# A change to a kernel

A Trainium2 kernel in raw Bass. Each change is traced through the code before it is run; then its result is given, and at the end why.

## The inputs

From the reference program:

~~~python
kernel_name = 'mk_xattn_ffn_d1_seqx_r4_7ac368'
~~~

The reference program's inputs, by name, type and shape:

~~~text
x: float32 [16, 256, 256]
ctx_1024: float32 [16, 256, 256]
mask_1x1xSxS2_ik0: int32 [1, 1, 256, 256]
L0_xattn_Wq_w: float32 [256, 256]
L0_xattn_Wq_b: float32 [256]
L0_xattn_Wk_w: float32 [256, 256]
L0_xattn_Wk_b: float32 [256]
L0_xattn_Wv_w: float32 [256, 256]
L0_xattn_Wv_b: float32 [256]
L0_xattn_Wo_w: float32 [256, 256]
L0_xattn_Wo_b: float32 [256]
L0_ffn_gate_w: float32 [8, 256]
L0_ffn_experts_gate_up: float32 [8, 704, 256]
L0_ffn_experts_down: float32 [8, 256, 352]
L0_ffn_shared_gate_w: float32 [704, 256]
L0_ffn_shared_up_w: float32 [704, 256]
L0_ffn_shared_down_w: float32 [256, 704]
L0_ffn_shared_expert_gate_w: float32 [1, 256]
~~~

## The kernel

This version passes the check below. Parts that the changes do not touch are left out, as marked.

~~~python
import concourse.bass as bass
from concourse import mybir
from contextlib import ExitStack
FP32 = mybir.dt.float32
FP16 = mybir.dt.float16
BF16 = mybir.dt.bfloat16
INT32 = mybir.dt.int32
UINT32 = mybir.dt.uint32
ALU = mybir.AluOpType
ACT = mybir.ActivationFunctionType
AX = mybir.AxisListType
P = 128
D = 256
NB = 16
# ... lines 15 to 26 left out
IC = [128, 128, 96]
FW = 2 * DC * INTER + len(IC) * D
NC = len(IC)
SHARED = 2 * INTER
TAIL = SHARED - 5 * P
SUP = [(0, 2 * NC), (DC * 2 * NC * P + NC * D, 2 * NC - 1)]
# ... lines 33 to 35 left out
ROWS = 48
EPS = 1e-5
MASKED = 2.0 ** 30
SCALE = DK ** -0.5
BLK = 512
NBLK = TOK // BLK
BT = BLK // P
# ... lines 43 to 50 left out
STEPS = [(blk, e) for blk in range(NBLK) for e in range(2)]
SW = 2 * 2 * FW
TERMS = ((0, 0), (1, 0), (0, 1))
def merged(n, c):
    return n % 2 == 1 and c == NC - 1
def ups(n, c):
    return (2 * NC - 1) * (n // 2) + NC * (n % 2) + c + 1
class Routing:
    pass
def block_kernel(nc, x, ctx, mask, w_in, bias_in, w_o, ffn_in, gate_in, ident_in, consts_in, tri_in, out, qk_scratch,
                 m_scratch, den_scratch, hT_dram, sw_dram, expert_rows, sorted_out):
    with ExitStack() as life:
        sb = lambda stack, n, s, t: stack.enter_context(nc.sbuf_tensor(n, s, t))
        sem = lambda n: life.enter_context(nc.semaphore(n))
# ... lines 65 to 68 left out
        moe = Routing()
        moe.identh = sb(life, "identh", [P, P], FP16)
        moe.neghalf = sb(life, "neghalf", [P, TT], FP32)
        moe.gh = sb(life, "gh", [P, DC, NG], FP16)
        moe.gl = sb(life, "gl", [P, DC, NG], FP16)
        moe.sc = sb(life, "sc", [P, TT, NE], FP32)
        moe.ex = sb(life, "ex", [P, TT, NE], FP32)
        moe.gate = sb(life, "gate", [P, TT], FP32)
        moe.top = sb(life, "top", [P, TT], FP32)
        moe.tot = sb(life, "tot", [P, TT], FP32)
        moe.best = sb(life, "best", [P, NT, NE], FP32)
        moe.which = sb(life, "which", [P, TT, NE], UINT32)
        moe.sel = sb(life, "sel", [P, 2, TT, NE], FP16)
        moe.chosen = sb(life, "chosen", [P, TOPK, TT, NE], FP32)
        moe.tri = sb(life, "tri", [P, 2 * P], FP16)
        moe.table = sb(life, "table", [P, 2 * NE], FP32)
        moe.base, moe.ids = moe.table[:, 0:NE], moe.table[:, NE:2 * NE]
        moe.place = sb(life, "place", [P, TT, NE], FP32)
        moe.pick = sb(life, "pick", [P, TOPK, TT, NE], FP32)
        moe.slotf = sb(life, "slotf_b", [P, TOPK, TT], FP32)
        moe.slot = sb(life, "slot", [P, TOPK, NT], UINT32)
        moe.hrow = [sb(life, f"hrow{i}", [P, TT, 2 * D], FP16) for i in range(3)]
        moe.s_sc = [sem(f"s_sc{i}") for i in range(3)]
        moe.s_slot = sem("s_slot")
        moe.wshared = sb(life, "wshared", [P, NT], FP32)
        moe.s_ex = sem("s_ex")
        moe.arena = sb(life, "arena", [P, SW + P], FP16)
        moe.sw = moe.arena[:, 0:SW].rearrange("p (l w) -> p l w", l=2)
        moe.qk = [sb(life, f"qk{i}", [P, 2, NP * SEQ], FP16) for i in range(2)]
        moe.kv2 = sb(life, "kv2", [P, NP * SEQ + 2 * TT * H * (DK + 1)], FP16)
        moe.q2 = sb(life, "q2", [P, NP * SEQ], FP16)
        moe.vx = [sb(life, f"vx{i}", [P, TT * H * (DK + 1)], FP32) for i in range(2)]
        moe.maskq = sb(life, "maskq", [P, 2, TT, SEQ], BF16)
        moe.awl = sb(life, "awl", [P, 3 * DC * D], FP16)
        moe.hl0 = sb(life, "hl0", [P, 3 * BLK], FP16)
        moe.xn = sb(life, "xn", [P, TT, D], FP32)
        moe.expo = [sb(life, f"p{i}", [P, 4, SEQ], FP32) for i in range(4)]
        moe.ps_st = [life.enter_context(nc.psum_tensor(f"ps_st{i}", [P, 4 * SEQ], FP32)) for i in range(2)]
        moe.ps_o = life.enter_context(nc.psum_tensor("ps_o", [P, HG * SEQ], FP32))
        moe.ps_m = [life.enter_context(nc.psum_tensor(f"ps_m{i}", [P, 2 * SEQ], FP32)) for i in range(2)]
        moe.hT = [h.rearrange("p (b l c t) -> p b l c t", b=2, l=2, c=DC) for h in (moe.qk[1][:, 0, :], moe.q2[:, :])]
        moe.hf = [moe.qk[1][:, 1, 2 * BLK * i:2 * BLK * (i + 1)].bitcast(FP32) for i in range(2)]
        moe.gs = [moe.maskq[:, :, :, :].rearrange("p a t k -> p (a t k)").bitcast(FP32), moe.vx[1][:, 0:BLK]]
        three = lambda h: h.rearrange("p (c t) -> p c t", c=3)
        moe.hh = [three(moe.awl[:, :]), three(moe.kv2[:, 0:3 * BLK])]
        moe.hl = [three(moe.hl0[:, :]), three(moe.kv2[:, 3 * BLK:6 * BLK])]
        moe.ps_g = [p[:, 0:BLK] for p in moe.ps_st]
        moe.ps_u = [p[:, BLK:2 * BLK] for p in moe.ps_st]
        moe.ps_d = [moe.ps_o[:, 0:2 * D], moe.ps_o[:, 2 * D:4 * D], moe.ps_m[0][:, :], moe.ps_m[1][:, :]]
        moe.f_w = [sem(f"f_w{i}") for i in range(4)]
        moe.f_ht = [sem(f"f_ht{i}") for i in range(2)]
        moe.f_gd = sem("f_gd"); moe.f_ud = sem("f_ud"); moe.f_si = sem("f_si"); moe.f_hf = sem("f_hf")
        moe.f_hh = sem("f_hh"); moe.f_hl = sem("f_hl"); moe.f_dn = sem("f_dn"); moe.f_acc = sem("f_acc")
        moe.f_gg = sem("f_gg")
        moe.f_c = sem("f_c"); moe.f_after = sem("f_after")
# ... lines 124 to 130 left out
        moe.carve = carve
        moe.consts = carve(2 * NE + NT + NTILE + 1, FP32)
        moe.lane = moe.consts[:, 2 * NE + NT + NTILE:]
        moe.zero_row = carve(2 * D, FP16)
        moe.after = carve(NE, INT32)
        moe.s_sel = sem("s_sel")
        moe.block = life.enter_context(nc.Block())
# ... lines 138 to 140 left out
def attention(nc, sb, sem, xr, fwh, fwl, ident, moe, x, ctx, mask, w_in, bias_in, w_o, ffn_in, gate_in, ident_in,
# ... lines 142 to 144 left out
    with ExitStack() as here:
        t = lambda n, s, d: sb(here, n, s, d)
        WA = 3 * DC * D + HG * D
        STAGE = FW // 2
# ... lines 149 to 198 left out
        hn = xn
# ... lines 200 to 222 left out
        s_s = sem("s_s"); s_mx = sem("s_mx"); s_mt = sem("s_mt"); s_nm = sem("s_nm"); s_mw = sem("s_mw")
        s_mr = [sem(f"s_mr{i}") for i in range(3)]
        s_st = sem("s_st"); s_e = sem("s_e"); s_pv = sem("s_pv")
        s_oc = sem("s_oc"); s_dw = sem("s_dw"); s_dr = sem("s_dr")
# ... lines 227 to 236 left out
        order = ["mask", "any"]
        slots = {"mt": 0, "rt": 0, "xt": 1, "ct": 2, "q": 3, "k": 4, "v": 5, "ht": 6, "o": 7, "hn": 2, "rh": 3, "lo": 4, "tw": 7,
                 "ex": 1, "route": 5}
# ... lines 240 to 249 stand in the diff
        when = {(kind, b): 8 * (b + lag[kind]) + slots[kind] for kind in slots for b in range(NB)}
        when.update(tail)
        RING = ("mt", "rt", "xt", "ct", "q", "k", "v", "ht", "o", "rk")
        def uses(i, u):
            return [(kind, b) for kind in RING for b in range(NB + 1) if when.get((kind, b)) == 8 * i + u]
# ... lines 255 to 261 left out
        moe.s_free = s_free
        moe.ring_uses = [len(order) - len(order) // 2, len(order) // 2]
        moe.s_th, moe.s_pv, moe.s_st, moe.s_tw = s_th, s_pv, s_st, s_tw
# ... lines 265 to 267 left out
        def units(i, u):
            g = 8 * i + u
            found = []
            for late in (LAG_S, LAG_T, LAG_V):
                found.append(divmod(g - late, 8) if 0 <= g - late < 8 * NB else None)
            return found
        pair, before = {}, {}
# ... lines 275 to 284 left out
        def wait_pair(eng, k):
            if before[k]:
                eng.wait_ge(s_mx if before[k][0] == "S" else s_e, before[k][1] + 1)
# ... lines 288 to 301 left out
        def sums_out(eng, b):
            eng.wait_ge(s_oc, b + 1)
# ... lines 304 to 328 left out
        LAST_T = 8 * NB - 1 + LAG_T
        paired = min(NC * p[1] + p[2] for g, p in filler.items() if p[0] == "up" and g > LAST_T)
        side = lambda k: 0 if k < paired else k % 2
        earlier = lambda k: k - 1 if k < paired else k - 2 if k - 2 >= paired or side(k) == 0 and k - 1 >= paired else \
            paired - 1 if side(k) == 0 else None
        def filled(i, u):
            return filler.get(8 * i + u)
        def down_to(n, j):
            return (ps_st[0] if n < 2 else ps_o)[:, j * D:(j + 1) * D]
        def taken(i, u, kind):
            found = filler.get(8 * i + u - 1)
            return found[1:] if found and found[0] == kind else None
        behind_down, behind_up, last_up, last_down = {}, {}, None, None
        for piece in queue:
# ... lines 343 to 348 left out
        ps_g, ps_u, ps_d = moe.ps_g, moe.ps_u, moe.ps_d
        gs, hf, f_hi, f_lo = moe.gs, moe.hf, moe.hh, moe.hl
        block = moe.block
        @block.sync
        def _(eng):
# ... lines 354 to 388 left out
            for i in range(ITER):
# ... lines 390 to 400 left out
                if i < NB:
# ... lines 402 to 409 left out
                    if i >= 3:
                        eng.wait_ge(s_st, 8 * (i - 2))
# ... lines 412 to 420 left out
                if i == NB:
# ... lines 422 to 429 left out
                    for j in range(14):
                        eng.wait_ge(s_st, 8 * (NB - 2) - 3 + j // 2)
# ... lines 432 to 435 left out
                if i == NB + 1:
                    for j in range(14, 2 * FW // CHUNK):
                        shared_weights(eng, moe, sw_dram, j)
                    eng.wait_ge(s_st, 8 * (NB - 1))
                    eng.wait_ge(s_tw, 16 * 4)
                    shared_rows(eng, moe, hT_dram, 1)
            for b in range(NB - LATE, NB):
                sums_out(eng, b)
                sums_in(eng, b)
                shares_out(eng, b)
                shares_in(eng, b)
                blk = b - NB + LATE + 2
                eng.wait_ge(s_tw, 32 * (blk + 1))
                shared_rows(eng, moe, hT_dram, blk)
                if b == NB - LATE:
                    eng.wait_ge(s_st, 8 * NB)
                    eng.dma_start(moe.consts, consts_in).then_inc(moe.f_c, 16)
            eng.wait_ge(s_pv, 4 * NB)
        @block.gpsimd
        def _(eng):
            chain = [0]
# ... lines 457 to 462 left out
            def power(b):
# ... lines 464 to 466 left out
                link(eng.tensor_scalar(ve[b % 2][:, :], mv[b % 2][:, :, 1], EPS, None, ALU.add))
# ... lines 468 to 473 left out
            eng.tensor_tensor(awl[:, 0:WV], aw32[:, 0:WV], awh[:, 0:WV], ALU.subtract).then_inc(s_awl, 1)
# ... lines 475 to 480 left out
            eng.tensor_tensor(awl[:, WV:WO], wv32[:, :], awh[:, WV:WO], ALU.subtract).then_inc(s_awl, 1)
            eng.wait_ge(s_wo, 16)
            link(eng.tensor_copy(woh[:, :], aw32[:, 0:HG * D]))
            eng.tensor_tensor(wol[:, :], aw32[:, 0:HG * D], woh[:, :], ALU.subtract).then_inc(s_awl, 1)
            def split_half(j):
                e, part = halves[j]
                pieces = [slice(n * STAGE // 4, (n + 1) * STAGE // 4) for n in range(4)]
                hi, lo = (w[:, place(e), part * STAGE:(part + 1) * STAGE] for w in (fwh, fwl))
# ... lines 489 to 498 left out
            for i in range(ITER):
# ... lines 500 to 502 left out
                if 0 <= b < NB:
# ... lines 504 to 506 left out
                    link(eng.tensor_scalar(fve[:, :], fmv[b % 2][:, :, 1], EPS, None, ALU.add))
                    eng.tensor_tensor(frstd[b % 2][:, :], fve[:, :], neghalf[:, :], ALU.pow).then_inc(s_pow2, 1)
                b = i - 4
                if 0 <= b < NB - LATE:
                    eng.wait_ge(s_rr, 64 * (b + 1))
                    eng.wait_ge(s_oc, b + 1)
                    for g in range(HG):
                        cols = slice(g * SEQ, (g + 1) * SEQ)
                        last = eng.tensor_tensor(o32[:, cols], o32[:, cols], rb[:, cols], ALU.mult)
                    last.then_inc(s_n, 1)
                    eng.wait_ge(s_onh, b + 1)
                    for g in range(HG):
                        last = eng.tensor_tensor(onl[:, g, :], o32[:, g * SEQ:(g + 1) * SEQ], onh[:, g, :], ALU.subtract)
# ... lines 520 to 527 left out
                        split_half(j)
            for b in range(ITER - 7, NB):
                eng.wait_ge(s_rh, b + 1)
                eng.wait_ge(s_rl, b + 1)
# ... lines 532 to 537 stand in the diff
            eng.wait_ge(s_ones, 1)
            eng.activation(bhl[0:1, :], b32[0:1, :], ACT.Copy).then_inc(s_bh, 1)
            eng.activation(bh2[32:33, :], b32[32:33, :], ACT.Copy).then_inc(s_bh, 1)
            eng.wait_ge(s_id, 16)
            eng.activation(identb[:, :], ident[:, :], ACT.Copy).then_inc(s_idb, 1)
            eng.activation(identh[:, :], ident[:, :], ACT.Copy).then_inc(s_idb, 1)
            eng.wait_ge(s_mbT, 1)
            eng.activation(mb_k[:, :, :], bank("mask")[:, :].rearrange("p (t q) -> p t q", t=TT), ACT.Copy).then_inc(s_mbk, 1)
            eng.wait_ge(s_anyb, 1)
            eng.activation(anyr[:, :], bank("any")[:, 0:SEQ], ACT.Copy).then_inc(s_any33, 1)
            eng.wait_ge(s_mbk, 1)
            eng.wait_ge(s_any33, 1)
            eng.nop().then_inc(s_free[0], 1)
# ... lines 551 to 556 stand in the diff
                        eng.wait_ge(s_small, 64)
                        eng.activation(gh[:, :, :], g32[:, :, :], ACT.Copy).then_inc(s_gh, 1)
                    for kind, b in uses(i, u):
                        if kind == "ht":
# ... lines 561 to 564 left out
                            eng.activation(hT[:, :, :, :].rearrange("p l c t -> p (l c t)"),
                                           bank((kind, b))[:, :].bitcast(FP16), ACT.Copy).then_inc(s_th, 1)
                            eng.wait_ge(s_th, b + 1)
                            eng.nop().then_inc(free((kind, b)), 1)
                        elif kind == "mt":
# ... lines 570 to 572 left out
                            eng.activation(nm[:, :], bank((kind, b))[0:H, 0:SEQ], ACT.Copy, scale=-1.0).then_inc(s_nm, 1)
                            eng.wait_ge(s_nm, b + 1)
                            eng.nop().then_inc(free((kind, b)), 1)
                        elif kind in ("xt", "ct"):
                            s_in, dst, s_out, s_used = (s_xt, xT[0], s_xh, s_q) if kind == "xt" else (s_ct, cT[0], s_ch, s_v)
# ... lines 578 to 580 left out
                            eng.activation(dst[:, :], bank((kind, b))[:, :], ACT.Copy).then_inc(s_out, 1)
                        elif kind in ("q", "k"):
                            s_in, dst, s_out, s_used = (s_q, qhl, s_qh, s_qw) if kind == "q" else (s_k, khl, s_kh, s_kw)
# ... lines 584 to 586 left out
                            eng.activation(dst[:, 0, :, :], bank((kind, b))[:, :].rearrange("p (h t) -> p h t", h=2),
                                           ACT.Copy).then_inc(s_out, 1)
                        elif kind == "v":
# ... lines 590 to 592 left out
                            if b >= 3:
                                eng.wait_ge(s_pv, 4 * (b - 2))
# ... lines 595 to 602 left out
                    if st:
                        n = 8 * st[0] + st[1]
                        eng.wait_ge(s_st, n + 1)
                        if n >= 4:
                            eng.wait_ge(s_pv, (n - 4) // 2 + 1)
                        if n == 3:
                            eng.wait_ge(s_gl, 1)
                        eng.activation(expo[n % 4][:, :, :], ps_st[pair["T", n]][:, :].rearrange("p (h q) -> p h q", h=4), ACT.Exp,
                                       scale=SCALE).then_inc(s_e, 1)
                    piece = taken(i, u, "up")
                    if piece:
                        n, c = piece
                        k = NC * n + c
                        rows = slice(P - TAIL, P) if merged(n, c) else slice(0, P)
                        eng.wait_ge(moe.f_hf, k + 1)
                        if n >= 2:
                            eng.wait_ge(moe.f_dn, 2 * (n - 1))
                        else:
                            eng.wait_ge(s_st, 8 * (NB - 1)) if n else eng.wait_ge(s_v, NB)
                        eng.activation(f_hi[n % 2][rows, c, :], hf[k % 2][rows, :], ACT.Copy).then_inc(moe.f_hh, 1)
                    if pv and pv[1] == 7:
                        b = pv[0]
                        eng.wait_ge(s_pv, 4 * b + 4)
                        if b:
                            eng.wait_ge(s_onl, b)
                        eng.activation(o32[:, :], ps_o[:, :], ACT.Copy).then_inc(s_oc, 1)
                    for b in now("rh", i, u):
# ... lines 630 to 633 left out
                        eng.activation(hrow[b % 3][:, :, 0:D], hn[:, :, :], ACT.Copy).then_inc(s_rh, 1)
                    for b in now("tw", i, u):
                        eng.dma_start(hT_dram[b, :, :], hT[:, :, :, :].rearrange("p l c t -> p (l c t)"))\
                            .then_inc(s_tw, 16)
                    for b in now("ex", i, u):
                        eng.wait_ge(s_sub, b + 1)
                        exponentials(eng, moe, b)
                    for b, step in dividing(i, u):
                        if step == 0 and b < NB - LATE:
                            sums_out(eng, b)
                        elif step == 1 and b < NB - LATE:
                            sums_in(eng, b)
                        elif step == 3 and b < NB - LATE:
                            shares_out(eng, b)
                        elif step == 4 and b < NB - LATE:
                            shares_in(eng, b)
                        elif step == (6 if b < NB - LATE else 7):
                            eng.wait_ge(s_n, b + 1)
                            if b:
# ... lines 653 to 675 stand in the diff
        def _(eng):
            chain = [0]
            def link(ins):
                chain[0] += 1
# ... lines 680 to 692 left out
            def normalise(b):
                eng.wait_ge(s_pow, b + 1)
                link(eng.tensor_tensor(rsa[:, :], rstd[b % 2][:, :], anyq[:, :], ALU.mult))
                if b:
                    eng.wait_ge(s_xt, b)
                if b >= 6:
                    eng.wait_ge(s_rl, b - 5)
                for tt in range(TT):
                    last = eng.tensor_scalar(xn[:, tt, :], xr[:, TT * b + tt, :], mv[b % 2][:, tt, 0:1],
# ... lines 702 to 707 stand in the diff
                    if j % 2 == 0:
                        eng.wait_ge(moe.f_dn, 2 * n + j // 2 + 1)
                    if j == 0 and n:
                        eng.wait_ge(moe.f_acc, 2 * n)
                    tile = xr[:, BT * blk + j, :]
                    src = down_to(n, j)
                    last = eng.scalar_tensor_tensor(tile, src, moe.wshared[:, BT * blk + j:BT * blk + j + 1], tile,
                                                    ALU.mult, ALU.add)
                    if j % 2:
                        last.then_inc(moe.f_acc, 1)
# ... lines 718 to 724 left out
            link(eng.tensor_scalar(nz[:, :, :], nz[:, :, :], 1.0, MASKED, ALU.subtract, ALU.mult))
            for tt in range(TT):
                last = eng.tensor_scalar(nz[:, tt, :], nz[:, tt, :], anyq[:, tt:tt + 1], None, ALU.mult)
            last.then_inc(s_mbf, 1)
            eng.wait_ge(s_mbf, 1)
            eng.tensor_copy(mb_q[:, :, :], nz[:, :, :]).then_inc(s_mbq, 1)
            eng.wait_ge(s_bh, 2)
# ... lines 732 to 757 stand in the diff
                        qt, hg = divmod(n, HG)
                        eng.wait_ge(s_s, 8 * b + n + 1)
                        if n == 0 and b >= 2:
                            eng.wait_ge(s_mt, b - 1)
                        eng.tensor_reduce(mx[b % 2][:, qt, :].rearrange("p (h g j) -> p h g j", h=2, g=HG)[:, :, hg, :],
                                          ps_st[pair["S", 8 * b + n]][:, :].rearrange("p (h j k) -> p h j k", h=2, j=2),
                                          axis=AX.X, op=ALU.max).then_inc(s_mx, 1)
# ... lines 765 to 770 left out
                    if i == 1 and u == 0:
                        eng.wait_ge(s_gh, 1)
                        eng.tensor_tensor(gl[:, :, :], g32[:, :, :], gh[:, :, :], ALU.subtract).then_inc(s_gl, 1)
                    for kind, b in uses(i, u):
                        if kind == "o":
                            eng.wait_ge(s_o, b + 1)
                            tiles = xr[:, TT * b:TT * b + TT, :]
                            eng.tensor_tensor(tiles, bank((kind, b))[:, :].rearrange("p (t d) -> p t d", t=TT), tiles,
                                              ALU.add).then_inc(s_res, 1)
# ... lines 780 to 808 left out
                        elif kind in ("xt", "ct"):
                            s_in, (hi, lo), s_out, s_used = (s_xh, xT, s_xl, s_q) if kind == "xt" else (s_ch, cT, s_cl, s_v)
                            eng.wait_ge(s_in, b + 1)
                            eng.tensor_tensor(lo[:, :], bank((kind, b))[:, :], hi[:, :], ALU.subtract).then_inc(s_out, 1)
                            eng.wait_ge(s_out, b + 1)
                            eng.nop().then_inc(free((kind, b)), 1)
                        elif kind in ("q", "k"):
                            s_in, hl, s_out = (s_qh, qhl, s_ql) if kind == "q" else (s_kh, khl, s_kl)
                            eng.wait_ge(s_in, b + 1)
                            eng.tensor_tensor(hl[:, 1, :, :], bank((kind, b))[:, :].rearrange("p (h t) -> p h t", h=2),
                                              hl[:, 0, :, :], ALU.subtract).then_inc(s_out, 1)
                            eng.wait_ge(s_out, b + 1)
                            eng.nop().then_inc(free((kind, b)), 1)
                    for b in now("hn", i, u):
# ... lines 823 to 827 left out
                        for tt in range(TT):
                            last = eng.tensor_scalar(hn[:, tt, :], xr[:, TT * b + tt, :], fmv[b % 2][:, tt, 0:1],
                                                     frstd[b % 2][:, tt:tt + 1], ALU.subtract, ALU.mult)
                        last.then_inc(s_hn, 1)
                    for b in now("lo", i, u):
                        eng.wait_ge(s_hn, b + 1)
                        eng.wait_ge(s_rh, b + 1)
                        eng.tensor_tensor(hrow[b % 3][:, :, D:2 * D], hn[:, :, :], hrow[b % 3][:, :, 0:D],
                                          ALU.subtract).then_inc(s_rl, 1)
# ... lines 837 to 839 left out
                    for b, step in dividing(i, u):
                        if b >= NB - LATE and step == 6:
                            eng.wait_ge(s_rr, 64 * (b + 1))
                            eng.tensor_tensor(o32[:, :], o32[:, :], rb[:, :], ALU.mult).then_inc(s_n, 1)
                        if b >= NB - LATE and step == 7:
                            eng.wait_ge(s_onh, b + 1)
                            eng.tensor_tensor(onl[:, :, :], o32[:, :].rearrange("p (g t) -> p g t", g=HG), onh[:, :, :],
                                              ALU.subtract).then_inc(s_onl, 1)
# ... lines 848 to 872 stand in the diff
            def masks(ps, plain, turned):
                for c in range(2):
                    rows = slice(64 * c, 64 * c + 64)
                    mm(ps[rows, 0:2 * SEQ], identb[rows, rows], plain[rows, :].unsqueeze(1).broadcast_to([64, 2, SEQ]),
                       start=True, stop=False)
                for c in range(2):
                    rows, other = slice(64 * c, 64 * c + 64), slice(64 - 64 * c, 128 - 64 * c)
                    mm(ps[rows, 2 * SEQ:4 * SEQ], identb[other, other],
                       turned[other, :].unsqueeze(1).broadcast_to([64, 2, SEQ]), start=True, stop=False)
            def scores(b, n):
                qt, hg = divmod(n, HG)
# ... lines 884 to 890 left out
                for pp in range(2):
                    for hh in range(2):
                        rows = slice(64 * hh, 64 * hh + ROWS)
                        at = (2 * hh + pp) * SEQ
                        last = mm(ps_s[:, at:at + SEQ], qs[b % 3][rows, 2 * hg + pp, qt * P:(qt + 1) * P],
                                  ks[b % 3][rows, 2 * hg + pp, :], start=False, stop=pp == 1)
                last.then_inc(s_s, 1)
            def scores_t(b, n):
                hg, kt = divmod(n, TT)
# ... lines 900 to 904 left out
                for pp in range(2):
                    for hh in range(2):
                        rows = slice(64 * hh, 64 * hh + ROWS + 1)
# ... lines 908 to 910 left out
                last.then_inc(s_st, 1)
            def values(b, hg):
                eng.wait_ge(s_e, 8 * b + 2 * hg + 2)
                if hg == 0:
                    eng.wait_ge(s_vx, 2 * b + 2)
                if hg == 0:
                    if b:
                        eng.wait_ge(s_oc, b)
# ... lines 919 to 924 left out
                last.then_inc(s_pv, 1)
# ... lines 926 to 933 left out
            def project(kind, b, w0, srcT, ones, bias):
                wait_bank(eng, (kind, b))
                o = bank((kind, b))
                for hh in range(2):
                    oo = o[:, hh * SEQ:(hh + 1) * SEQ]
                    mm(oo, bhl[:, bias * D + hh * P:bias * D + (hh + 1) * P], ones, start=True, stop=False)
                    for dc in range(DC):
                        at = w0 + dc * D + hh * P
                        for wl, xl in TERMS:
                            w = (awh, awl)[wl]
# ... lines 944 to 949 stand in the diff
                for qt in range(TT):
                    at = kt * SEQ + qt * P
                    last = eng.transpose(bank("mask")[:, at:at + P], nz[:, qt, kt * P:(kt + 1) * P], ident[:, :])
# ... lines 953 to 956 left out
            last.then_inc(s_anyb, 1)
            eng.wait_ge(s_idb, 1)
            eng.wait_ge(s_mbq, 1)
# ... lines 960 to 965 stand in the diff
                        if kind == "o":
                            wait_bank(eng, (kind, b))
                            eng.wait_ge(s_onl, b + 1)
# ... lines 969 to 978 left out
                        elif kind == "ht":
# ... lines 980 to 985 left out
                        elif kind == "rt":
# ... lines 987 to 1000 left out
                        elif kind == "mt":
                            wait_bank(eng, (kind, b))
                            eng.wait_ge(s_mx, 8 * b + 8)
# ... lines 1004 to 1012 left out
                        elif kind == "q":
# ... lines 1014 to 1019 left out
                        elif kind == "k":
# ... lines 1021 to 1024 left out
                        elif kind == "v":
# ... lines 1026 to 1035 left out
                                        last = mm(o, cT[xl][:, at:at + P], w[:, WV + dc * D:WV + (dc + 1) * D],
                                                  start=False, stop=dc == DC - 1 and xl == 1)
                            last.then_inc(s_v, 1)
                    if st:
# ... lines 1040 to 1084 stand in the diff
    link(eng.tensor_reduce(moe.tot[:, :], moe.ex[:, :, :], axis=AX.X, op=ALU.add))
    link(eng.reciprocal(moe.tot[:, :], moe.tot[:, :]))
    link(eng.tensor_tensor(moe.sc[:, :, :], moe.ex[:, :, :], moe.tot[:, :].unsqueeze(2).broadcast_to([P, TT, NE]), ALU.mult))
    yield
    for tt in range(TT):
        last = eng.max(moe.best[:, TT * b + tt, :], moe.sc[:, tt, :])
    link(last)
    for tt in range(TT):
        last = eng.max_index(moe.which[:, tt, :], moe.best[:, TT * b + tt, :], moe.sc[:, tt, :])
# ... lines 1094 to 1098 left out
    eng.tensor_tensor(moe.sel[:, b % 2, :, :], moe.chosen[:, 0, :, :], moe.chosen[:, 1, :, :], ALU.add).then_inc(s_sel, 1)
def logits(eng, link, moe, ps, s_sub):
# ... lines 1101 to 1103 left out
    eng.tensor_tensor(moe.ex[:, :, :], found[:, :, 0:NE], moe.top[:, :].unsqueeze(2).broadcast_to([P, TT, NE]),
                      ALU.subtract).then_inc(s_sub, 1)
def ranks(eng, moe, ps, b):
    below, ones = moe.tri[:, 0:P], moe.tri[:, P:2 * P]
    first, second = moe.sel[:, b % 2, 0, :], moe.sel[:, b % 2, 1, :]
    eng.matmul(ps[:, 64:72], below, first, start=True, stop=True)
    eng.matmul(ps[:, 72:80], below, second, start=True, stop=False)
    eng.matmul(ps[:, 72:80], ones, first, start=False, stop=True)
    eng.matmul(ps[:, 80:88], ones, first, start=True, stop=False)
# ... lines 1113 to 1117 left out
def slots_of(eng, link, moe, b):
    rows = slice(TT * b, TT * b + TT)
# ... lines 1120 to 1122 left out
    eng.tensor_copy(moe.slot[:, :, rows], moe.slotf[:, :, :]).then_inc(moe.s_slot, 1)
# ... lines 1124 to 1130 left out
def exponentials(eng, moe, b):
    eng.activation(moe.ex[:, :, :], moe.ex[:, :, :], ACT.Exp).then_inc(moe.s_ex, 1)
    eng.activation(moe.wshared[:, TT * b:TT * b + TT], moe.gate[:, :], ACT.Exp, scale=-1.0).then_inc(moe.s_ex, 1)
# ... lines 1134 to 1148 left out
def shared_weights(eng, moe, sw_dram, i):
    cols = slice(i * CHUNK, (i + 1) * CHUNK)
    part = sum(cols.start >= end for end in (SDOWN[0], SUP[1][0], SDOWN[1]))
    eng.dma_start(moe.sw[:, :, cols], sw_dram[:, :, cols].rearrange("l p w -> p l w")).then_inc(moe.f_w[part], 16)
def chunks(part):
    ends = (0, SDOWN[0], SUP[1][0], SDOWN[1], 2 * FW)
    return 16 * ((ends[part + 1] - ends[part]) // CHUNK)
def shared_rows(eng, moe, hT_dram, blk):
    if blk >= 2:
        eng.wait_ge(moe.f_gd, NC * 2 * (blk - 1))
    eng.dma_start(moe.hT[blk % 2][:, :, :, :, :].rearrange("p b l c t -> p b (l c t)"),
                  hT_dram[2 * blk:2 * blk + 2, :, :].rearrange("b p c -> p b c")).then_inc(moe.f_ht[blk % 2], 16)
# ... lines 1161 to 1165 left out
def shared_up(eng, moe, n, c, half, o):
    blk, e = STEPS[n]
    first, blocks = SUP[e]
    col = (blocks // 2 + c) if half else blocks - 1 if merged(n, c) else c
    for dc in range(DC):
        at = first + (dc * blocks + col) * P
        for wl, xl in TERMS:
            last = eng.matmul(o[:, :], moe.sw[:, wl, at:at + P], moe.hT[blk % 2][:, :, xl, dc, :],
                              start=dc == 0 and (wl, xl) == (0, 0), stop=dc == DC - 1 and xl == 1)
    return last
def shared_down(eng, moe, n, j, o, hh, hl):
    e = STEPS[n][1]
    for c in range(NC):
        at = SDOWN[e] + c * D
        for wl, xl in ((0, 0), (1, 0)) if merged(n, c) else TERMS:
            last = eng.matmul(o, (hh, hl)[xl][:, c, j * P:(j + 1) * P], moe.sw[:, wl, at:at + D],
                              start=c == 0 and (wl, xl) == (0, 0),
                              stop=c == NC - 1 and (wl, xl) == ((1, 0) if merged(n, c) else (0, 1)))
    return last
def ffn(nc, sb, sem, xr, fwh, fwl, ident, moe, consts_in, hT_dram, sw_dram, expert_rows, sorted_out, out):
    identh, best, wshared, slot = moe.identh, moe.best, moe.wshared, moe.slot
    if True:
# ... lines 1188 to 1193 left out
        zero_row, after = moe.zero_row, moe.after
# ... lines 1195 to 1216 left out
        gs, hf, hh, hl = moe.gs, moe.hf, moe.hh, moe.hl
        ps_g, ps_u, ps_d = moe.ps_g, moe.ps_u, moe.ps_d
# ... lines 1219 to 1222 left out
        f_gd, f_ud, f_si, f_hf, f_hh = moe.f_gd, moe.f_ud, moe.f_si, moe.f_hf, moe.f_hh
        f_hl, f_dn, f_acc = moe.f_hl, moe.f_dn, moe.f_acc
# ... lines 1225 to 1235 left out
        def _(eng):
# ... lines 1237 to 1256 left out
            for n in range(2 * NBLK):
                eng.wait_ge(r_add, 2 * n + 2)
                eng.wait_ge(f_acc, 4 * (n // 2) + 3 + n % 2)
# ... lines 1260 to 1276 left out
        def _(eng):
            def shared(n):
                for c in range(NC):
                    k = NC * n + c
                    rows = slice(P - TAIL, P) if merged(n, c) else slice(0, P)
                    eng.wait_ge(f_gd, k + 1)
# ... lines 1283 to 1316 left out
        def _(eng):
# ... lines 1318 to 1322 left out
            def tables():
# ... lines 1324 to 1329 left out
                at, step = 0, 1
                while step < NE:
                    eng.tensor_copy(ends[1 - at][:, 0:step], ends[at][:, 0:step])
                    link(eng.tensor_tensor(ends[1 - at][:, step:NE], ends[at][:, step:NE], ends[at][:, 0:NE - step], ALU.add))
                    at, step = 1 - at, 2 * step
# ... lines 1335 to 1363 left out
            def combine(n):
                blk, e = STEPS[n]
# ... lines 1366 to 1378 left out
            def shared(n, also=iter(())):
                for c in range(NC):
                    k = NC * n + c
                    rows = slice(P - TAIL, P) if merged(n, c) else slice(0, P)
# ... lines 1383 to 1387 left out
                    up = ps_g if merged(n, c) else ps_u
                    eng.tensor_tensor(hf[k % 2][rows, :], up[k % 2][rows, :], gs[k % 2][rows, :], ALU.mult).then_inc(f_hf, 1)
                    eng.wait_ge(f_hh, k + 1)
                    low = hh[n % 2][0:TAIL, c, :] if merged(n, c) else hl[n % 2][:, c, :]
# ... lines 1392 to 1445 left out
        def _(eng):
            mm = eng.matmul
            def up(n):
                blk, e = STEPS[n]
# ... lines 1450 to 1463 left out
            def down(n):
# ... lines 1465 to 1541 left out
def kernel(x, ctx_1024, mask_1x1xSxS2_ik0, L0_xattn_Wq_w, L0_xattn_Wq_b, L0_xattn_Wk_w, L0_xattn_Wk_b,
# ... lines 1543 to 1550 left out
    def rows(w):
# ... lines 1552 to 1564 left out
    gate, up, down = a(L0_ffn_shared_gate_w).T, a(L0_ffn_shared_up_w).T, a(L0_ffn_shared_down_w).T
# ... lines 1566 to 1599 left out
~~~

## The check

Each version is built for the chip and then run in the instruction-level simulator with its race detector on. The run must end, and the outputs must be finite and agree with the reference within bounds. A version can fail by a data race, a semaphore race, a deadlock, NaN or inf, wrong values, a read of memory that it has not written, or a refusal by the build. The simulator fills memory that was never written with NaN and refuses most reads of bytes that still belong to an earlier tile.

## Change 1, to the kernel above

~~~diff
--- before.py
+++ after.py
@@ -240,10 +240,10 @@
         lag = {"mt": 2, "xt": 0, "ct": 0, "q": 0, "k": 0, "v": 0, "o": 4, "ht": 5, "rt": 6, "hn": 5, "rh": 5, "lo": 5, "tw": 5,
                "ex": 6, "route": 6}
         ITER = NB + 5
-        LATE = 2
+        LATE = 1
         LAG_S, LAG_T, LAG_V = 8, 20, 21
         tail = {("rt", 13): 151, ("ex", 13): 152, ("route", 13): 153,
-                ("o", 14): 149, ("hn", 14): 150, ("rh", 14): 151, ("lo", 14): 152, ("ht", 14): 153, ("tw", 14): 154,
+                ("o", 14): 150, ("hn", 14): 151, ("rh", 14): 151, ("lo", 14): 152, ("ht", 14): 153, ("tw", 14): 154,
                 ("rt", 14): 154, ("ex", 14): 155, ("route", 14): 156,
                 ("o", 15): 155, ("hn", 15): 156, ("rh", 15): 156, ("lo", 15): 157, ("ht", 15): 158, ("tw", 15): 159,
                 ("rt", 15): 159, ("ex", 15): 160, ("route", 15): 160, ("rk", NB): 161}
@@ -532,6 +532,28 @@
                 scatter(eng, moe, b, hrow[b % 3], expert_rows)
         @block.scalar
         def _(eng):
+            def shared_activation(i, u):
+                piece = filled(i, u)
+                if piece and piece[0] == "up":
+                    n, c = piece[1:]
+                    k = NC * n + c
+                    eng.wait_ge(moe.f_gd, k + 1)
+                    if k >= 2:
+                        eng.wait_ge(moe.f_hf, k - 1)
+                    elif k == 1:
+                        eng.wait_ge(s_pv, 4 * (NB - 2))
+                    else:
+                        eng.wait_ge(s_s, 8 * NB)
+                    if k >= paired:
+                        rows = slice(P - TAIL, P) if merged(n, c) else slice(0, P)
+                        eng.activation(gs[k % 2][rows, :], ps_g[side(k)][0:TAIL if merged(n, c) else P, :],
+                                       ACT.Silu).then_inc(moe.f_si, 1)
+                    elif merged(n, c):
+                        eng.wait_ge(moe.f_hl, k - 1)
+                        eng.activation(gs[k % 2][P - TAIL:, :], ps_g[side(k)][0:TAIL, :], ACT.Tanh, scale=0.5)
+                        eng.activation(hf[k % 2][P - TAIL:, :], ps_g[side(k)][0:TAIL, :], ACT.Copy).then_inc(moe.f_si, 1)
+                    else:
+                        eng.activation(gs[k % 2][:, :], ps_g[side(k)][:, :], ACT.Tanh, scale=0.5).then_inc(moe.f_si, 1)
             eng.wait_ge(s_aw, 16)
             eng.activation(awh[:, 0:WV], aw32[:, 0:WV], ACT.Copy).then_inc(s_awh, 1)
             eng.wait_ge(s_bias, 32)
@@ -551,6 +573,9 @@
             eng.nop().then_inc(s_free[1], 1)
             for i in range(ITER):
                 for u in range(8):
+                    first = 8 * i + u > LAST_T
+                    if first:
+                        shared_activation(i, u)
                     if i == 0 and u == 3:
                         eng.wait_ge(s_small, 64)
                         eng.activation(awh[:, WV:WO], wv32[:, :], ACT.Copy).then_inc(s_awh, 1)
@@ -653,23 +678,8 @@
                                 eng.wait_ge(s_o, b)
                             eng.activation(onh[:, :, :], o32[:, :].rearrange("p (g t) -> p g t", g=HG),
                                            ACT.Copy).then_inc(s_onh, 1)
-                    piece = filled(i, u)
-                    if piece and piece[0] == "up":
-                        n, c = piece[1:]
-                        k = NC * n + c
-                        eng.wait_ge(moe.f_gd, k + 1)
-                        if k >= 2:
-                            eng.wait_ge(moe.f_hf, k - 1)
-                        elif k == 1:
-                            eng.wait_ge(s_pv, 4 * (NB - 2))
-                        else:
-                            eng.wait_ge(s_s, 8 * NB)
-                        if merged(n, c):
-                            eng.wait_ge(moe.f_hl, k - 1)
-                            eng.activation(gs[k % 2][P - TAIL:, :], ps_g[side(k)][0:TAIL, :], ACT.Tanh, scale=0.5)
-                            eng.activation(hf[k % 2][P - TAIL:, :], ps_g[side(k)][0:TAIL, :], ACT.Copy).then_inc(moe.f_si, 1)
-                        else:
-                            eng.activation(gs[k % 2][:, :], ps_g[side(k)][:, :], ACT.Tanh, scale=0.5).then_inc(moe.f_si, 1)
+                    if not first:
+                        shared_activation(i, u)
             eng.wait_ge(s_tw, 16 * NB)
             eng.wait_ge(s_sw, 16 * 8)
         @block.vector
@@ -702,6 +712,49 @@
                                              rsa[:, tt:tt + 1], ALU.subtract, ALU.mult)
                 last.then_inc(s_xn, 1)
                 eng.wait_ge(s_xn, b + 1)
+            def shared_low(i, u):
+                piece = taken(i, u, "up")
+                if piece:
+                    n, c = piece
+                    k = NC * n + c
+                    rows = slice(P - TAIL, P) if merged(n, c) else slice(0, P)
+                    eng.wait_ge(moe.f_hh, k + 1)
+                    if n >= 2:
+                        eng.wait_ge(moe.f_dn, 2 * (n - 1))
+                    elif n == 1:
+                        eng.wait_ge(s_pv, 4 * (NB - 1))
+                    low = f_hi[n % 2][0:TAIL, c, :] if merged(n, c) else f_lo[n % 2][:, c, :]
+                    eng.tensor_tensor(low, hf[k % 2][rows, :], f_hi[n % 2][rows, c, :], ALU.subtract).then_inc(moe.f_hl, 1)
+                piece = taken(i, u, "down")
+                if piece:
+                    combine_filler(piece[0])
+            def shared_product(i, u):
+                piece = filled(i, u)
+                if piece and piece[0] == "up":
+                    n, c = piece[1:]
+                    k = NC * n + c
+                    rows = slice(P - TAIL, P) if merged(n, c) else slice(0, P)
+                    eng.wait_ge(moe.f_si, k + 1)
+                    up = ps_g if merged(n, c) else ps_u
+                    if k >= paired:
+                        if not merged(n, c):
+                            eng.wait_ge(moe.f_ud, ups(n, c))
+                        eng.wait_ge(moe.f_hl, k - 1)
+                        eng.tensor_tensor(hf[k % 2][rows, :], up[side(k)][rows, :], gs[k % 2][rows, :],
+                                          ALU.mult).then_inc(moe.f_hf, 1)
+                        return
+                    g = hf[k % 2][rows, :] if merged(n, c) else ps_g[side(k)][:, :]
+                    eng.scalar_tensor_tensor(gs[k % 2][rows, :], gs[k % 2][rows, :], 1.0, g, ALU.add, ALU.mult)\
+                        .then_inc(moe.f_gg, 1)
+                    eng.wait_ge(moe.f_gg, k + 1)
+                    if not merged(n, c):
+                        eng.wait_ge(moe.f_ud, ups(n, c))
+                    if k >= 2:
+                        eng.wait_ge(moe.f_hl, k - 1)
+                    else:
+                        eng.wait_ge(s_st, 8 * (NB - 2))
+                    eng.scalar_tensor_tensor(hf[k % 2][rows, :], gs[k % 2][rows, :], 0.5, up[side(k)][rows, :],
+                                             ALU.mult, ALU.mult).then_inc(moe.f_hf, 1)
             def combine_filler(n):
                 blk, e = STEPS[n]
                 for j in range(BT):
@@ -732,26 +785,16 @@
             eng.tensor_tensor(bhl[32:33, :], b32[32:33, :], bh2[32:33, :], ALU.subtract).then_inc(s_bl, 1)
             for i in range(ITER):
                 for u in range(8):
+                    first = 8 * i + u > LAST_T
+                    if first:
+                        shared_product(i, u)
+                    else:
+                        shared_low(i, u)
                     if 8 * i + u == LAST_T + 3:
                         eng.wait_ge(s_st, 8 * NB)
                         eng.memset(moe.zero_row, 0.0).then_inc(moe.f_after, 1)
                     if (i, u) == (NB + 1, 0):
                         shared_gate(eng, link, moe, range(0, 2 * TT * FILL - 2 * TT))
-                    piece = taken(i, u, "up")
-                    if piece:
-                        n, c = piece
-                        k = NC * n + c
-                        rows = slice(P - TAIL, P) if merged(n, c) else slice(0, P)
-                        eng.wait_ge(moe.f_hh, k + 1)
-                        if n >= 2:
-                            eng.wait_ge(moe.f_dn, 2 * (n - 1))
-                        elif n == 1:
-                            eng.wait_ge(s_pv, 4 * (NB - 1))
-                        low = f_hi[n % 2][0:TAIL, c, :] if merged(n, c) else f_lo[n % 2][:, c, :]
-                        eng.tensor_tensor(low, hf[k % 2][rows, :], f_hi[n % 2][rows, c, :], ALU.subtract).then_inc(moe.f_hl, 1)
-                    piece = taken(i, u, "down")
-                    if piece:
-                        combine_filler(piece[0])
                     s, _, _ = units(i, u)
                     if s:
                         b, n = s
@@ -848,25 +891,10 @@
                         if step == 2:
                             eng.wait_ge(s_dr, 16 * (b + 1))
                             eng.reciprocal(den[:, :], den[:, :]).then_inc(s_rc, 1)
-                    piece = filled(i, u)
-                    if piece and piece[0] == "up":
-                        n, c = piece[1:]
-                        k = NC * n + c
-                        rows = slice(P - TAIL, P) if merged(n, c) else slice(0, P)
-                        eng.wait_ge(moe.f_si, k + 1)
-                        g = hf[k % 2][rows, :] if merged(n, c) else ps_g[side(k)][:, :]
-                        eng.scalar_tensor_tensor(gs[k % 2][rows, :], gs[k % 2][rows, :], 1.0, g, ALU.add, ALU.mult)\
-                            .then_inc(moe.f_gg, 1)
-                        eng.wait_ge(moe.f_gg, k + 1)
-                        if not merged(n, c):
-                            eng.wait_ge(moe.f_ud, ups(n, c))
-                        if k >= 2:
-                            eng.wait_ge(moe.f_hl, k - 1)
-                        else:
-                            eng.wait_ge(s_st, 8 * (NB - 2))
-                        up = ps_g if merged(n, c) else ps_u
-                        eng.scalar_tensor_tensor(hf[k % 2][rows, :], gs[k % 2][rows, :], 0.5, up[side(k)][rows, :],
-                                                 ALU.mult, ALU.mult).then_inc(moe.f_hf, 1)
+                    if first:
+                        shared_low(i, u)
+                    else:
+                        shared_product(i, u)
         @block.tensor
         def _(eng):
             mm = eng.matmul
@@ -944,6 +972,46 @@
                             last = mm(oo, w[:, at:at + P], srcT[xl][:, dc * SEQ:(dc + 1) * SEQ], start=False,
                                       stop=dc == DC - 1 and xl == 1)
                 return last
+            def shared_piece(i, u):
+                piece = filled(i, u)
+                if piece and piece[0] == "up":
+                    n, c = piece[1:]
+                    blk, e = STEPS[n]
+                    k = NC * n + c
+                    if c == 0 and e == 0:
+                        eng.wait_ge(moe.f_ht[blk % 2], 16 * (blk // 2 + 1))
+                    if c == 0 and n < 2:
+                        eng.wait_ge(moe.f_w[2 * n], chunks(2 * n))
+                    prior = earlier(k)
+                    for half, o, s_out in ((0, ps_g[side(k)], moe.f_gd), (1, ps_u[side(k)], moe.f_ud)):
+                        if merged(n, c) and half:
+                            continue
+                        if k == 0:
+                            eng.wait_ge(s_mx, 8 * NB)
+                        elif prior is None:
+                            eng.wait_ge(s_e, 8 * NB)
+                        elif half or merged(*divmod(prior, NC)):
+                            eng.wait_ge(moe.f_hf, prior + 1)
+                        else:
+                            eng.wait_ge(moe.f_gg if prior < paired else moe.f_si, prior + 1)
+                        if behind_down.get(k) is not None:
+                            eng.wait_ge(moe.f_acc, 2 * behind_down[k] + half + 1)
+                        shared_up(eng, moe, n, c, half, o).then_inc(s_out, 1)
+                elif piece:
+                    n = piece[1]
+                    eng.wait_ge(moe.f_hl, NC * n + NC)
+                    if n < 2:
+                        eng.wait_ge(moe.f_w[2 * n + 1], chunks(2 * n + 1))
+                    if n < 2:
+                        eng.wait_ge(moe.f_hf, behind_up[n] + 1)
+                    elif n == 2:
+                        eng.wait_ge(s_oc, NB)
+                    else:
+                        eng.wait_ge(moe.f_acc, 2 * n)
+                    for j in range(BT):
+                        last = shared_down(eng, moe, n, j, down_to(n, j), f_hi[n % 2], f_lo[n % 2])
+                        if j % 2:
+                            last.then_inc(moe.f_dn, 1)
             eng.wait_ge(s_id, 16)
             eng.wait_ge(s_mbf, 1)
             for kt in range(TT):
@@ -960,6 +1028,9 @@
             for i in range(ITER):
                 for u in range(8):
                     s, st, pv = units(i, u)
+                    first = 8 * i + u > LAST_T
+                    if first:
+                        shared_piece(i, u)
                     if s:
                         scores(*s)
                     for kind, b in uses(i, u):
@@ -1040,45 +1111,8 @@
                         scores_t(*st)
                     if pv and pv[1] % 2 == 1:
                         values(pv[0], pv[1] // 2)
-                    piece = filled(i, u)
-                    if piece and piece[0] == "up":
-                        n, c = piece[1:]
-                        blk, e = STEPS[n]
-                        k = NC * n + c
-                        if c == 0 and e == 0:
-                            eng.wait_ge(moe.f_ht[blk % 2], 16 * (blk // 2 + 1))
-                        if c == 0 and n < 2:
-                            eng.wait_ge(moe.f_w[2 * n], chunks(2 * n))
-                        prior = earlier(k)
-                        for half, o, s_out in ((0, ps_g[side(k)], moe.f_gd), (1, ps_u[side(k)], moe.f_ud)):
-                            if merged(n, c) and half:
-                                continue
-                            if k == 0:
-                                eng.wait_ge(s_mx, 8 * NB)
-                            elif prior is None:
-                                eng.wait_ge(s_e, 8 * NB)
-                            elif half or merged(*divmod(prior, NC)):
-                                eng.wait_ge(moe.f_hf, prior + 1)
-                            else:
-                                eng.wait_ge(moe.f_gg, prior + 1)
-                            if behind_down.get(k) is not None:
-                                eng.wait_ge(moe.f_acc, 2 * behind_down[k] + half + 1)
-                            shared_up(eng, moe, n, c, half, o).then_inc(s_out, 1)
-                    elif piece:
-                        n = piece[1]
-                        eng.wait_ge(moe.f_hl, NC * n + NC)
-                        if n < 2:
-                            eng.wait_ge(moe.f_w[2 * n + 1], chunks(2 * n + 1))
-                        if n < 2:
-                            eng.wait_ge(moe.f_hf, behind_up[n] + 1)
-                        elif n == 2:
-                            eng.wait_ge(s_oc, NB)
-                        else:
-                            eng.wait_ge(moe.f_acc, 2 * n)
-                        for j in range(BT):
-                            last = shared_down(eng, moe, n, j, down_to(n, j), f_hi[n % 2], f_lo[n % 2])
-                            if j % 2:
-                                last.then_inc(moe.f_dn, 1)
+                    if not first:
+                        shared_piece(i, u)
 def route(eng, link, moe, b, s_sel):
     rows = slice(TT * b, TT * b + TT)
     eng.wait_ge(moe.s_ex, 2 * b + 2)
~~~

### Trace

1. The diff, in order.
 - `LATE = 2` becomes 1. This touches the `range(NB - LATE, NB)` loop on sync, `b < NB - LATE` on gpsimd and scalar, and `b >= NB - LATE` on vector.
 - `tail`: ("o",14) moves from 149 to 150, and ("hn",14) from 150 to 151.
 - Scalar: the up piece's activation becomes `shared_activation`. From `paired` on it uses Silu. It is called first in a unit when `8 * i + u > LAST_T`. It touches `gs`, `ps_g`, `f_gd`, `f_hf`, `f_si`.
 - Vector: `shared_low` and `shared_product`. After LAST_T the product comes first and the low part last. They touch `gs`, `hf`, `f_lo`, `f_gg`, `f_hf`, `f_hl`, `f_acc`.
 - Tensor: `shared_piece`, first after LAST_T. The reuse wait becomes `f_gg if prior < paired else f_si`.

2. Numbers. LAST_T = 8*16 - 1 + 20 = 147. ITER = 21, so units run 0..167. INTER = 128+128+96 = 352, SHARED = 704, TAIL = 64. With TT = 2, a batch has 256 tokens and a 512-token block covers two batches, so there are 8 blocks. `SUP` and `SDOWN` are unchanged.

3. Ring order. The default for ("ht",13) is 8*(13+5)+6 = 150, and ("o",14) is now also 150. Does a shared unit upset the banks? `RING` lists "ht" before "o", and `uses(i, u)` gives the same order on PE, scalar and vector. The code that builds `order` is left out. What is printed is consistent. hn14 at 151 follows ht13 at 150. rh14 is also at 151 and waits on another engine, as batch 15 does at 156.

4. Normalising batch 14 on gpsimd. `b = i - 4` gives b = 14 at i = 18, inside ITER. It waits `s_rr >= 64*15` and `s_oc >= 15`. Batch 14's V part ends on PE at 8*14+7+21 = 140, and scalar copies `ps_o` there. Scalar now issues steps 0, 1, 3 and 4 for b = 14, since 14 < 15, and step 6 writes `onh` after `s_n >= 15`. Vector skips steps 6 and 7 for b = 14, so `s_n` and `s_onl` get one increment per batch. For b = 15 vector does both. The batch is neither doubled nor lost.

5. Silu path. Is the value the same? Before: tanh(g/2), then (tanh + 1)*g, then times 0.5 and up, which is silu(g)*up. Now: `gs` = Silu(`ps_g`) and `hf` = up*`gs`. For a merged piece, `gs[P-TAIL:]` takes Silu of `ps_g[0:64]` and `up` is `ps_g` rows 64..127, as in the tanh form. ScalarE and VectorE may read PSUM, and the vector product has one PSUM input, which the Trainium skill's PSUM page allows.

6. Buffers. Scalar overwrites `gs[k % 2]` after `f_hf >= k-1`, so the product of k-2 has read it. Vector overwrites `hf[k % 2]` after `f_hl >= k-1`, and that low part itself waited `f_hh`. PE overwrites `ps_g` after `f_si >= prior+1`, or after `f_hf` for a merged prior, whose vector product also reads `ps_g`. `ps_u` waits `f_hf`. `f_gg` rises only for k < paired, and the visible PE wait on it is limited to prior < paired. `f_si` still rises once per k. These accesses are ordered.

7. Turned order on vector. Can product k wait for a low part that follows it? Product k at unit g needs `f_hl >= k-1`, the low part of k-2. With ups in consecutive units, k-2 is at g-2 and its low part ends unit g-1. At 147 the old order runs low(146) then product(147); at 148 product(148) precedes low(147). This closes.

8. Piece first on PE. A down piece needs `f_hl >= NC*n + NC`. If its last up were in the unit just before, that low part would end vector's same unit, after any "o" evacuation that itself needs PE's later "o" matmuls. An up piece right behind a down in `ps_st[0]` would similarly meet `combine_filler` too late. The queue and filler placement are left out (lines 304 to 328 and 343 to 348), so this stays undecided.

9. The sync tail, by hand. The lines are `for b in range(NB - LATE, NB):`, `blk = b - NB + LATE + 2`, `shared_rows(eng, moe, hT_dram, blk)`.
 Before, LATE = 2: b = 14 gives blk 2 and b = 15 gives blk 3.
 Now, LATE = 1: only b = 15 runs, and blk = 15 - 16 + 1 + 2 = 2. The load of blk 3 has left this loop. `consts_in` is still issued, now at b = 15, so `f_c` gets its 16.

10. Does anything printed replace blk 3? The printed early load is `shared_rows(eng, moe, hT_dram, 1)` at i = NB + 1. Scalar took over the division DMAs of batch 14 but received no `shared_rows`. The diff changes nothing in `ffn`. Its sync lines 1237 to 1256 are left out, so whether that loop starts at 3 or 4 is not shown. `LATE` is a local of `attention`, and no printed name passes it to `ffn`. Before the change, blk 3 was loaded in the attention tail, so a later loop that loads each block once would begin at 4.

11. What the loss does. Blocks 1, 3, 5, 7 share `hT[1]` and `f_ht[1]`, 16 per load. A filler up piece of n = 6 waits `f_ht[1] >= 16*(3//2+1)` = 32. Block 1 gives 16. The next odd load, blk 5, first waits `f_gd >= NC*2*(5-1)` = 24, which needs the gate matmuls of n = 0..7, and n = 6 and 7 belong to blk 3. So PE waits for 32 on `f_ht[1]` while the loader waits for PE: a cycle. Even without that, a loader starting at blk 4 waits `f_gd >= 18`, reached at n = 5, and then stops at blk 5.

12. Could blk 2 alone hang now? It is issued after batch 15's sums and shares, which need `s_oc >= 16`, from unit 148. Its f_gd wait is 6, met by n = 0 and 1. n = 4 follows at least 12 up pieces, the first no earlier than the scores' end at 135. No cycle shows there.

13. Weighing. The Silu rewrite and its buffer waits close, with the `f_si` reuse wait on `ps_g` the riskiest new access. The fault that stands out is the missing load of blk 3, a certain hang on every schedule unless the unseen sync part of `ffn` loads that block. The piece-first order is a second possible hang. Forecast: the run stops with PE waiting on `f_ht[1]`.

Verdict before the run: it deadlocks (chance of passing: 35 in 100).

### Result

The version deadlocked.

~~~text
DeadlockException: Deadlock detected!
simulate(): machine quiescent with 5 timeline(s) still parked — deadlock:
  Core 0: PE waits for SP, SP waits for DVE, DVE waits for ACT, ACT waits for PE.
  Core 0: PE is stuck at I-13488 (EventSemaphore, just before kernel.py:1207): f_ht1 (Sem110) is 16 and must be >= 32. SP I-11140 (DMACopy, kernel.py:1193) would add 16, but comes 357 instructions after I-10075, where SP is stuck; 1 more instruction would add to it.
  Core 0: SP is stuck at I-10075 (TensorLoad, kernel.py:1281): f_rows (Sem217) is 0 and must be >= 1. DVE I-12429 (TensorScalarPtr, kernel.py:1380) would add 1, but comes 13 instructions after I-12406, where DVE is stuck; 1 more instruction would add to it.
  Core 0: DVE is stuck at I-12406 (EventSemaphore, just before kernel.py:1423): f_si (Sem113) is 18 and must be >= 19. ACT I-11565 (Activation, kernel.py:1319) would add 1, but comes 1 instruction after I-11564, where ACT is stuck; 29 more instructions would add to it.
  Core 0: ACT is stuck at I-11564 (EventSemaphore, just before kernel.py:1319): f_gd (Sem111) is 18 and must be >= 19. PE I-13494 (Matmult, kernel.py:1207) would add 1, but comes 6 instructions after I-13488, where PE is stuck; 29 more instructions would add to it.
  Core 0: PL is stuck at I-11197 (DMACopy, kernel.py:1300): r_ys (Sem233) is 0 and must be >= 1. ACT I-11597 (Activation, kernel.py:1347) would add 1, but comes 22 instructions after I-11564, where ACT is stuck; 70 more instructions would add to it.
~~~

## Trying a fix

Steps 9 to 11 found this fault: f_ht1 holds only block 1's 16, and the reported SP DMACopy plus one more would be blocks 5 and 7. `LATE = 1` lost block 3's load. A separate load after `consts_in` restores it and keeps its former order.

~~~diff
--- before.py
+++ after.py
@@ -451,4 +451,7 @@
                     eng.wait_ge(s_st, 8 * NB)
                     eng.dma_start(moe.consts, consts_in).then_inc(moe.f_c, 16)
+            for blk in range(2 + LATE, 4):
+                eng.wait_ge(s_tw, 32 * (blk + 1))
+                shared_rows(eng, moe, hT_dram, blk)
             eng.wait_ge(s_pv, 4 * NB)
         @block.gpsimd
~~~

With `LATE = 1` the new loop loads block 3 once, raising f_ht1 to 32. Its `f_gd >= 12` protects `hT[1]` until block 1's matmuls end; the failed run reached 18, so that wait closes. No other input load follows it in the attention tail. The remaining risk is later code that the hang hid, likely a left-out `ffn` wait on `f_gg`, which now stops at `paired`, or a value mismatch. The counts favour a pass. Chance of passing: 79 in 100.

The patched version passed the check.

The pass confirms that block 3's load was what the deadlock lacked; the patched version was not run on a chip. "would be blocks 5 and 7" is an inference about the left-out `ffn` loader. The patch cures the fault and keeps the whole change. Block 2's load and `consts_in` still follow batch 15's transfers, where at `LATE = 2` they preceded them. By the code, a block loop of its own, apart from `b`, would also do; it was not run.

## Why change 1 failed

A semaphore wait closes only if the increments already made and those that can still be made reach its count. `LATE` bounded both VectorE's normalisation and SP's tail loop, whose body also loads shared blocks. At 2, the loop's two passes supplied the two loads. By the code, a chip would hang too: no instruction that can be reached raises the semaphore. The Trainium skill's hang-debugging page names unsatisfiable semaphore waits as a cause. Not run.

The trace in hindsight. The forecast was right. Steps 9 and 10 decided it, with step 11's count of 16 against 32.

Step 11, "A filler up piece of n = 6", is false: ACT and DVE are stopped in `ffn`'s `shared` code, so the piece is n = 6, c = 0 there. Its "the loader waits for PE" holds only through a chain: SP stands at `f_rows`, before the load, not at `f_gd` 24.

Step 10 left the `ffn` loader open; the message settles that no block 3 load came in time. Step 8 rested on left-out filler code; the patched version keeps the piece-first order and passed, which settles that doubt for the simulator.

To carry over. When a constant that bounds a loop is changed, evaluate every use of it in that loop's body, side duties such as block loads included, and count the increments left for each later wait.
